# A change to a kernel

A Trainium2 kernel in raw Bass. Each change is traced through the code before it is run; then its result is given, and at the end why.

## The inputs

From the reference program:

~~~python
kernel_name = 'mk_flamingo_gated_d4_seqx_r8_a27d3c'
~~~

The reference program's inputs, by name, type and shape:

~~~text
x: float32 [32, 128, 128]
ctx_1024: float32 [32, 128, 128]
mask_BxSxS2_ff0: float32 [32, 128, 128]
mask_BxS2_ik0: int32 [32, 128]
g_xattn: float32 [4]
g_ffn: float32 [4]
L0_xattn_wq: float32 [128, 128]
L0_xattn_bq: float32 [128]
L0_xattn_wk: float32 [128, 128]
L0_xattn_bk: float32 [128]
L0_xattn_wv: float32 [128, 128]
L0_xattn_bv: float32 [128]
L0_xattn_wo: float32 [128, 128]
L0_xattn_bo: float32 [128]
L0_ffn_w1: float32 [512, 128]
L0_ffn_w2: float32 [128, 512]
L1_ffn_w_gate: float32 [512, 128]
L1_ffn_w_up: float32 [512, 128]
L1_ffn_w_down: float32 [128, 512]
L2_xattn_w_q: float32 [128, 128]
L2_xattn_w_kv: float32 [128, 16]
L2_xattn_w_concat: float32 [128, 128]
L2_ffn_switch_w: float32 [128, 8]
L2_ffn_switch_b: float32 [8]
L2_ffn_w1: float32 [8, 128, 512]
L2_ffn_b1: float32 [8, 512]
L2_ffn_w2: float32 [8, 512, 128]
L2_ffn_b2: float32 [8, 128]
L3_xattn_WQ: float32 [128, 128]
L3_xattn_WK: float32 [128, 128]
L3_xattn_WV: float32 [128, 128]
L3_xattn_WO: float32 [128, 128]
L3_ffn_W_exp: float32 [128, 512]
L3_ffn_b_exp: float32 [512]
L3_ffn_up_weights: float32 [9, 256, 2, 2]
L3_ffn_up_bias: float32 [512]
L3_ffn_down_weights: float32 [9, 256, 2, 2]
L3_ffn_W_con: float32 [512, 128]
L3_ffn_b_con: float32 [128]
L3_ffn_down_bias: float32 [128]
~~~

## The kernel

This version passes the check below. Parts that the changes do not touch are left out, as marked.

~~~python
from contextlib import ExitStack
import concourse.bass as bass
from concourse import mybir
ALU = mybir.AluOpType
ACT = mybir.ActivationFunctionType
AX = mybir.AxisListType
F32 = mybir.dt.float32
BF16 = mybir.dt.bfloat16
F16 = mybir.dt.float16
I32 = mybir.dt.int32
P = 128
NT = 32
NH, DH = 16, 8
NG, HG = 4, 4
NPART = 3
HR = 32
QT = 4
NQ = NT // QT
NP = NT // 2
HID = 512
# ... lines 21 to 23 left out
NT_PART = NT // PARTS
# ... lines 25 to 27 left out
RW = P + 1
# ... lines 29 to 36 left out
ROUTE_RING = 16
# ... lines 38 to 44 left out
SCORE_SCALE = DH ** -0.5
# ... lines 46 to 48 left out
ORDER = ["L0", "F0", "L1", "F1", "L2", "F2", "L3", "F3"]
def gated_layers(nc, A, out, q_scratch, v_scratch, o_scratch, slot_in, slot_out):
    phases = ORDER[:ORDER.index(LAST_PHASE) + 1]
    ctx = ExitStack()
    with ctx:
# ... lines 54 to 58 left out
        bank = [bank_pair[i // 2][:, i % 2, :] for i in range(8)]
        x = sb("x", [P, NT * P])
        context = sb("context", [P, NT * P])
        contextT = sb("contextT", [P, NT * P])
        k_one = sb("k_one", [P, 2, HG, QT * P])
        shared = k_one[:, :, :, :].rearrange("p b i f -> p (b i f)")
# ... lines 65 to 72 left out
        ident_bf = sb("ident_bf", [P, P], BF16)
        ident_half = sb("ident_half", [P, P], F16)
        ones = sb("ones", [P, P])
# ... lines 76 to 81 stand in the diff
        l0_T = sb("l0_T", [P, 4, P])
        bq_row = sb("bq_row", [P, P])
        bv_row = sb("bv_row", [P, P])
# ... lines 85 to 96 left out
        l2_wkv = sb("l2_wkv", [P, 2, P])
# ... lines 98 to 107 left out
        ring_homes = (context[:, 0:IN_CONTEXT * (HID + BW)].rearrange("p (n f) -> p n f", f=HID + BW),
# ... lines 109 to 119 left out
        returned = (k_one[:, 0, :, :].rearrange("p i f -> p (i f)"), context[:, 0:NT_PART * P])
        keep_home = [ap.rearrange("r (t b c) -> r t b c", b=HG, c=HR)
# ... lines 122 to 130 left out
        ident_blocks = sb("ident_blocks", [P, HR])
        ident_blocks_bf = sb("ident_blocks_bf", [P, HR], BF16)
# ... lines 133 to 147 left out
        q_one = sb("q_one", [P, 2, HG, QT * P])
        mask_f = q_one[0:NT, 0, 0:2, :].rearrange("t i f -> t (i f)")
        column_no = probs_space[:, 0:HG * P].rearrange("p (b k) -> p b k", k=P)
        slot_hid = probs_space[:, 2 * HID:4 * HID].rearrange("p (b f) -> p b f", b=2)
# ... lines 152 to 157 stand in the diff
        hid2 = hid_space[:, 2 * HID:4 * HID].rearrange("p (b f) -> p b f", b=2)
        xn_ahead = q_one[:, 1, 0:2, :].rearrange("p n (j d) -> p n j d", d=P)
        xnT_ahead = q_one[:, 1, 2:4, :]
# ... lines 161 to 163 left out
        head_of = sb("head_of", [P, NH])
        one_head = sb("one_head", [P, HG])
        max_row = sb("max_row", [P, HG])
        VALS = 2 * QT
        VW = 32
        vals = sb("vals", [P, VALS, NH, VW])
        o_heads_space = sb("o_heads", [P, 4 * P])
        nmax = sb("nmax", [P, 2, 2, NH])
# ... lines 172 to 175 left out
        o_inv = sb("o_inv", [P, NH])
# ... lines 177 to 184 left out
        bit_gate = q_one[:, 1, 0:2, :].rearrange("p n f -> p (n f)").rearrange("p (n f) -> p n f", f=HID)
# ... lines 186 to 188 left out
        at = ROUTE_RING * RW
        ring = late[:, 0:at].rearrange("p (n d) -> p n d", d=RW)
        off_max = sb("off_max", [P, NT, NE])
        logits = late[:, at:at + 2 * QT * NE].rearrange("p (b t e) -> p b t e", b=2, e=NE)
        route_a = late[:, at + 64:at + 96].rearrange("p (t e) -> p t e", e=NE)
        ranks = late[:, at + 96:at + 224].rearrange("p (b n t e) -> p b n t e", b=2, n=2, e=NE)
        starts = late[:, at + 224:at + 224 + (QT + 1) * NE].rearrange("p (t e) -> p t e", e=NE)
        dest = late[:, at + 264:at + 328].rearrange("p (b t e) -> p b t e", b=2, e=NE)
        quad_m = late[:, at + 328:at + 332]
        at += 344
        slot_of, slot_w = (late[0:1, at + i * NS_PART * (NE - 1):at + (i + 1) * NS_PART * (NE - 1)]
# ... lines 200 to 208 left out
        earlier = sb("earlier", [P, P], BF16)
        slot_space = q_one[:, 1, :, :].rearrange("p i f -> p (i f)")
# ... lines 211 to 241 left out
        def S(name):
            name = shared_name(name)[0]
            if name not in s:
                s[name] = sem(name)
            return s[name]
# ... lines 247 to 253 left out
        def live(u, n=NT):
            return not isinstance(u, int) or 0 <= u < n
# ... lines 256 to 264 left out
        def tile_of(buf, t):
            return buf[:, bass.ds(t * P, P)]
        def column(buf, t):
            return buf[:, bass.ds(t, 1)]
        def over_blocks(ap, n):
            return ap.unsqueeze(1).broadcast_to([ap.shape[0], n, ap.shape[1]])
        ATT = {"L0": dict(number=0, gate=0, lag=5), "L2": dict(number=1, gate=2, lag=2),
               "L3": dict(number=2, gate=3, lag=2)}
        SPLIT_BY_POOL = ("L0", "L3")
        X_LEAD = 10
        NORMS = {"F0": 0, "L1": NT, "F1": 2 * NT, "L2": 3 * NT, "L3": 4 * NT, "F3": 5 * NT}
# ... lines 276 to 284 left out
        def first_of(quad_no):
            return quad_no % (NQ // PARTS) == 0
# ... lines 287 to 292 left out
        def iterations(layer):
            return range(-1 - PROJECT if layer == "L0" else -X_LEAD, NT + (R_ROW - QT + 1 if layer == "L2" else ATT[layer]["lag"]))
        def quad_done(t, after):
            return (t - after) // QT if (t - after) % QT == 0 and 0 <= (t - after) // QT < NQ else None
        def quad(t, lead):
            return (t + lead) // QT if (t + lead) % QT == 0 and 0 <= t + lead < NT else None
        def past(eng, name, n):
            if n > 0:
                eng.wait_ge(S(name), n)
        def xt_bank(layer, u):
            return bank[5 if layer == "F0" and u < 3 else 6]
        def rows_in(slot):
            way, n = slot % WAYS, slot // WAYS
            return (f"q_out_slot_in{way}" if way < 2 else f"st_v_slot_in{way - 2}"), 16 * (NQ // 2 + n)
        def weights_in(slot):
            way, n = slot % WAYS, slot // WAYS
            return ((f"L0_oo_slot_w{way}", 16 * (NT // 2 + n)) if way < 2 else
                    (f"L0_v_slot_w{way - 2}", 16 * (NQ // 2 + n)))
        def rows_out(slot):
            return f"G_back{slot % OUT_RING}", 16 * (slot // OUT_RING)
        def bit_pairs(layer):
# ... lines 314 to 319 stand in the diff
        def _(sp):
            tok = "b s d -> s b d"
            def layer0_weight(i, name):
                sp.dma_start(l0_nat[:, i, :], A[name]).then_inc(S("w_l0"), 16)
            def chunk_load(c):
# ... lines 325 to 332 left out
                sp.dma_start(context[:, columns].rearrange("p (b d) -> p b d", d=P),
# ... lines 334 to 337 left out
            def row(name):
                return A[name].unsqueeze(0).broadcast_to([P, A[name].shape[0]])
            def later_weights():
                sp.dma_start(l2_wq[:, :], A["L2_xattn_w_q"]).then_inc(S("w_att"), 16)
                for i in range(2):
                    sp.dma_start(l2_wkv[:, i, :].rearrange("p (h d) -> p h d", d=DH),
                                 A["L2_xattn_w_kv"][:, i * DH:(i + 1) * DH].unsqueeze(1).broadcast_to([P, NH, DH])
# ... lines 345 to 354 left out
                sp.dma_start(up_row[:, :], A["L3_ffn_up_bias"].unsqueeze(0)).then_inc(S("w_f3"), 16)
                sp.dma_start(mask_nat[:, :], A["mask_BxS2_ik0"]).then_inc(S("keep_in"), 16)
            def l0_rows():
                for t in iterations("L0"):
                    u = t - 2
                    if live(u):
                        wait(sp, "t_on", u + 1)
                        sp.dma_start(o_scratch[u].rearrange("h i d -> i h d"),
                                     o_tok[:, u % 2, :].rearrange("i (h d) -> i h d", d=DH)
# ... lines 364 to 375 left out
                    if c is not None:
                        past(sp, "t_xt", c - 1)
                        sp.wait_ge(S(f"q_out_slot_in{c % 2}"), 16 * (c // 2 + 1))
                        sp.dma_start(row_quads[c % 2].rearrange("i j (h d) -> i (j h) d", d=DH),
# ... lines 380 to 382 left out
                    if c is not None:
                        past(sp, "t_pv", 2 * (QT * c - QT))
                        sp.wait_ge(S(f"st_v_slot_in{c % 2}"), 16 * (c // 2 + 1))
                        sp.dma_start(vals[:, c % 2 * QT:c % 2 * QT + QT, :, 0:DH].rearrange("k j h d -> k (j h) d"),
# ... lines 387 to 471 left out
            def store(t, p):
                u = t - 1
                if live(u):
                    wait(sp, done, u + 1 + before)
                    sp.dma_start(out[bass.ds(u, 1)].rearrange("u s d -> (u s) d"),
                                 tile_of(x, u)).then_inc(S("stored"), 16)
# ... lines 478 to 480 left out
        def _(pool):
# ... lines 482 to 523 left out
            def norm_of(first, n, keep_scale=False):
                at, mean2, diff2 = slice(first, first + n), twice_mean[:, 0:n], spread[:, 0:n]
# ... lines 526 to 546 left out
            pool.wait_ge(S("a_xn"), NQ)
# ... lines 548 to 605 left out
            def down_begins():
                for i in range(2):
                    pool.wait_ge(S(f"q_out_slot_in{i}"), 16 * NQ // 2)
# ... lines 609 to 662 left out
            def rounded_F1(stats_before):
                pairs, steps = bit_pairs("F1"), NP + 2
# ... lines 665 to 692 left out
            if "F2" in phases:
# ... lines 694 to 728 left out
                for s_no in range(NS):
# ... lines 730 to 737 left out
                    elif s_no == 5:
                        scatter(NQ - 2)
                    elif s_no == 7:
                        rows_of_quad(NQ - 1)
                    elif s_no == 9:
                        scatter(NQ - 1)
                    elif s_no == 11:
                        pool.wait_ge(S("t_pv"), 2 * 2 * NT)
                        pool.iota(column_no, [[-HR, HG], [1, P]], base=0, channel_multiplier=0,
# ... lines 747 to 760 left out
        def _(act):
            def row(name):
                return A[name].unsqueeze(0).broadcast_to([P, A[name].shape[0]])
# ... lines 764 to 771 left out
            def project(c):
                n = c + 1
                if live(n, NQ):
                    act.wait_ge(S("a_norm"), chunk_of(n) + 1)
                    past(act, "a_xt", n - 1)
                    for j in range(QT):
                        u = QT * n + j
                        m = act.activation(xn_ahead[:, n % 2, j, :], tile_of(x, u), ACT.Identity,
                                           bias=shift[:, u:u + 1], scale=rstd[:, u:u + 1])
                    m.then_inc(S("a_xn"), 1)
                if live(c, NQ):
                    act.wait_ge(S("a_xt"), c + 1)
                    past(act, "a_qp", 2 * (c - 1))
                    act.activation(xnT_ahead[:, c % 2, :], bank[c % 2], ACT.Copy).then_inc(S("a_xe"), 1)
                    if c < NQ // 2:
                        act.activation(contextT[:, QT * P * c:QT * P * (c + 1)], bank[2 + c % 2], ACT.Copy
                                       ).then_inc(S("a_ctxT"), 1)
            def attention(layer):
                number, own, lag = ATT[layer]["number"], layer != "L0", ATT[layer]["lag"]
                tiles, quads = number * NT, number * NQ
                own_quads = quads - NQ
                if not own:
                    act.wait_ge(S("one_head"), 1)
                def quad_bank(c):
                    return bank[2] if layer == "L2" and c == 0 else bank[5]
                def exponentials(u, g):
                    act.wait_ge(S("t_s2"), 2 * (tiles + u) + g + 1)
                    past(act, "t_pv", 2 * (tiles + u - 1) + g + 1)
                    act.activation(probs[:, 2 * g:2 * g + 2, :, :].rearrange("k g i q -> k (g i q)"),
                                   bank_pair[1][:, :, :].rearrange("k g f -> k (g f)"),
                                   ACT.Exp).then_inc(S("t_ex"), 1)
                def one_head_keys(c, i):
                    if i == 0:
# ... lines 805 to 812 stand in the diff
                    act.wait_ge(S("t_qa"), quads + c + 1)
                    act.activation(q_one[:, c % 2, i, :], q_all[:, c % 2, :], ACT.Copy, scale=one_head[:, i:i + 1]
                                   ).then_inc(S("t_q23" if i >= 2 else "t_q01"), 1)
                def iteration(t):
                    c = quad(t, 5)
                    if c is not None:
                        past(act, "t_s1", 2 * (tiles + QT * (c - 1)))
                        act.wait_ge(S("t_qp" if own else "t_xt"), (own_quads if own else 0) + c + 1)
# ... lines 821 to 839 stand in the diff
                        one_head_keys(quad(t, 3), 2)
                    if live(t):
                        exponentials(t, 0)
                    u = t - 1
                    if live(u):
                        act.wait_ge(S("t_pv"), 2 * (tiles + u) + 2)
                        past(act, "t_ut", tiles + u - 1)
                        act.activation(o_heads[:, u % 2, :], bank[4][:, 0:2 * P], ACT.Copy).then_inc(S("t_ue"), 1)
                    u, w = t - lag, t - R_XT
                    if layer == "L2" and live(w):
                        act.wait_ge(S("R_xt"), w + 1)
                    if live(u):
                        act.wait_ge(S("t_ot"), tiles + u + 1)
                        past(act, "t_yp", tiles + u - 1)
                        act.activation(oT[:, u % 2, :], bank[7][:, 0:P], ACT.Copy).then_inc(S("t_oe"), 1)
                    if layer == "L2" and live(w):
                        past(act, "R_lp", w - 1)
                        act.activation(xnT[:, w % 2, :], bank[7][:, 2 * P:3 * P], ACT.Copy).then_inc(S("R_xe"), 1)
                    c = quad(t, 6)
                    if own and c is not None:
                        act.wait_ge(S("t_xt"), quads + c + 1)
                        past(act, "t_qp", own_quads + c)
                        act.activation(xnT_quad[:, :], quad_bank(c), ACT.Copy).then_inc(S("t_xe"), 1)
                    u = t + X_LEAD
                    if own and live(u):
                        past(act, "t_xt", quads + u // QT)
                        act.wait_ge(S("norms"), NORMS[layer] + u + 1)
                        act.activation(xn_quad[:, u % QT, :], x[:, u * P:(u + 1) * P], ACT.Identity,
                                       bias=shift[:, u:u + 1], scale=rstd[:, u:u + 1]).then_inc(S("t_xn"), 1)
                    if quad(t, 4) is not None and (own or t > -3):
                        one_head_keys(quad(t, 4), 1)
                    if quad(t, 3) is not None and (own or t > -3):
                        one_head_keys(quad(t, 3), 3)
                    if layer in SPLIT_BY_POOL and quad(t, 2) is not None:
                        one_head_queries(quad(t, 2), 0)
                    if quad(t, 2) is not None:
                        one_head_queries(quad(t, 2), 2)
                    if layer in SPLIT_BY_POOL and quad(t, 1) is not None:
                        one_head_queries(quad(t, 1), 1)
                    if quad(t, 1) is not None:
# ... lines 880 to 882 left out
                    if not own:
                        project(t + PROJECT)
                return iteration
# ... lines 886 to 891 stand in the diff
                            act.wait_ge(S("bit_hp"), 2 * (pairs + u) + r + 1)
                            if gated:
                                past(act, "bit_hm", 2 * (u - 1) + r + 1)
                                g = act.activation(bit_gate[:, r, :], bank[2 * r], ACT.Silu,
                                                   scale=small[:, u % 2, 12 + r:13 + r])
                            else:
                                past(act, "bit_ht", pairs + u - 1)
                                g = act.activation(bit_hid[:, 2 * (u % 2) + r, :], bank[2 * (u % 2) + r], ACT.Gelu,
                                                   scale=small[:, u % 2, 12 + r:13 + r])
                            g.then_inc(S("bit_ge"), 1)
                    u = j + 5
                    if live(u, NP):
                        past(act, "bit_qx", pairs + u - 1)
                        act.wait_ge(S("norms"), NORMS[layer] + 2 * u + 2)
                        for n in (2 * u, 2 * u + 1):
                            m = act.activation(xn_quad[:, n % 4, :], tile_of(x, n), ACT.Identity,
                                               bias=shift[:, n:n + 1], scale=rstd[:, n:n + 1])
                        m.then_inc(S("bit_xn"), 1)
                    u = j + 4
                    if live(u, NP):
                        act.wait_ge(S("bit_xt"), pairs + u + 1)
# ... lines 913 to 918 stand in the diff
                        past(act, "bit_yp", pairs + v - 1)
                        act.activation(bit_hidT[:, v % 2, :], bank[4 + v % 2].bitcast(F16)[:, 0:2 * HID], ACT.Copy,
                                       bias=-HALF_ZERO).then_inc(S("bit_he"), 1)
                    if next_iteration is not None and j in SCALAR_BETWEEN:
                        if j == min(SCALAR_BETWEEN):
                            act.wait_ge(S("bit_qx"), 2 * NP)
# ... lines 925 to 928 left out
            iteration = attention("L0")
            for t in iterations("L0"):
# ... lines 931 to 933 left out
                if "F0" in phases and t > NT:
                    bit_ffn("F0", False, range(t - NT - 6, t - NT - 5) if t < NT + 4 else range(-2, NP))
            if "L1" in phases:
                load_table(ACT.Exp)
                def l1(t, p):
                    if live(t + 3):
                        wait(act, "L1_xt", t + 4)
                        wait(act, "L1_sp", t + 2)
                        act.activation(xnT[:, 1 - p, :], bank[1 - p][:, 0:P], ACT.Copy).then_inc(S("L1_xe"), 1)
# ... lines 943 to 949 left out
                    if live(t):
                        wait(act, "L1_tp", t + 1)
                        wait(act, "L1_pv", t - 1)
                        act.activation(oT[:, p, :], bank[4 + p][:, 0:P], ACT.Copy).then_inc(S("L1_te"), 1)
                each_tile(act, l1, lead=3)
            if "F1" in phases:
                iteration = attention("L2")
                load_table(ACT.Silu)
                bit_ffn("F1", True, range(-5, NP), iteration)
                load_table(ACT.Exp)
            if "L2" in phases:
                for t in range(-2, NT + 2):
                    iteration(t)
            if "F2" in phases:
                last_iteration = attention("L3")
                def routing_weights(part):
                    at = slice(part * NT_PART, (part + 1) * NT_PART)
                    act.wait_ge(S("R_hot"), (part + 1) * NQ // PARTS)
                    act.activation(off_max[:, at, :], off_max[:, at, :], ACT.Exp).then_inc(S("R_exp"), 1)
                routing_weights(0)
                load_table(ACT.Gelu_apprx_tanh)
                act.wait_ge(S("t_pv"), 2 * 2 * NT)
                for t in range(-2, NS):
# ... lines 973 to 976 left out
                    if live(t + 2, NS):
                        act.wait_ge(S("G_xt"), t + 3)
                        past(act, "G_hp", t + 1)
                        act.activation(slot_xT[:, t % 2, :], bank[2 + t % 2][:, 0:P], ACT.Copy
# ... lines 981 to 997 left out
            if "F3" in phases:
                def f3(t, p):
                    if live(t + 2):
                        wait(act, "F3_xt", t + 3)
                        wait(act, "F3_hp", t + 1)
                        act.activation(xnT[:, p, :], bank[4 + p][:, 0:P], ACT.Copy).then_inc(S("F3_xe"), 1)
# ... lines 1004 to 1014 left out
        def _(pe):
            pe.wait_ge(S("pool_set"), SET_IDENT)
            def fill_wait(n, b=7):
                for _ in range(n):
                    pe.matmul(bank[b], ones_bf[:, :], over_blocks(ones_bf[:, :], HG), start=True, stop=True)
# ... lines 1020 to 1023 left out
            def project(c):
                n = c + 1
                if live(n, NQ):
# ... lines 1027 to 1032 left out
                    for j in range(QT):
                        m = pe.transpose(bank[2 + n % 2][:, j * P:(j + 1) * P], tile_of(context, QT * n + j), ident[:, :])
                    m.then_inc(S("a_xt"), 1)
                if live(c, NQ):
# ... lines 1037 to 1044 left out
                    for j in range(QT):
                        m = pe.matmul(bank[7][:, j * P:(j + 1) * P], tile_of(contextT, QT * c + j),
                                      l0_T[:, 2, :], start=True, stop=True)
                    m.then_inc(S("a_qp"), 1)
                if c == 0:
                    for j in range(QT):
                        m = pe.matmul(bank[6][:, j * P:(j + 1) * P], tile_of(contextT, j), l0_T[:, 1, :],
                                      start=True, stop=True)
                    m.then_inc(S("t_kp"), 1)
            def attention(layer):
                number, own = ATT[layer]["number"], layer != "L0"
                lag, masked = ATT[layer]["lag"], layer == "L3"
                tiles, quads = number * NT, number * NQ
                own_tiles, own_quads = tiles - NT, quads - NQ
# ... lines 1059 to 1062 left out
                def quad_bank(c):
                    return bank[2] if layer == "L2" and c == 0 else bank[5]
                wq, wk, wv, wo = {
                    "L0": (None, l0_T[:, 1, :], None, l0_T[:, 3, :]),
                    "L2": (l2_wq[:, :], l2_wkv[:, 0, :], l2_wkv[:, 1, :], l2_wo[:, :]),
                    "L3": (l3_wq[:, :], l3_wkv[:, 0, :], l3_wkv[:, 1, :], l3_wo[:, :])}[layer]
                def group(buf, u, g):
# ... lines 1070 to 1075 stand in the diff
                        pe.wait_ge(S("t_q01"), 2 * (quads + u // QT + 1))
                        past(pe, "t_ex", 2 * (tiles + u) + g)
                    if live(v):
                        pe.wait_ge(S("t_qa"), quads + v // QT + 1)
                        pe.wait_ge(S("t_k1"), HG * (quads + v // QT + 1))
                        past(pe, "t_mx", 2 * (tiles + v) + (1 - f))
                    if masked:
                        for b in range(HG):
                            at = slice(HR * b, HR * b + HR)
                            for s in range(2):
                                if live(u):
                                    rows = slice(HR * (2 * g + s), HR * (2 * g + s) + HR)
                                    pe.matmul(bank[2 + s].rearrange("k (i q) -> k i q", i=HG)[:, :, at],
                                              future_rep[rows, b, :], over_blocks(keep_rep(rows, u, b), HG),
                                              start=b == 0, stop=False)
                                if live(v):
                                    rows = slice(HR * (2 * f + s), HR * (2 * f + s) + HR)
                                    pe.matmul(bank[s].rearrange("q (i k) -> q i k", i=HG)[:, :, at],
                                              past_rep[rows, b, :], over_blocks(ident_blocks_bf[rows, :], HG),
# ... lines 1095 to 1101 stand in the diff
                                          start=not masked, stop=True)
                            if s == 1:
                                m.then_inc(S("t_s1"), 1)
                    if live(v) and not live(u) and v < 2:
                        fill_wait(3 + 2 * (v == 1 and f == 0), 3)
                    if live(u):
                        pe.wait_ge(S("t_nm"), tiles + u + 1)
                        for s in range(2):
                            first = HR * (2 * g + s)
# ... lines 1111 to 1114 left out
                        if 2 * u + g < 2:
                            fill_wait(3)
                def weighted_values(u, g):
                    pe.wait_ge(S("t_ex"), 2 * (tiles + u) + g + 1)
# ... lines 1119 to 1125 stand in the diff
                    for s in range(2):
                        for j in range(HG):
                            first = VW * (2 * HG * g + 2 * j + s) - VW // 2 * s
                            m = pe.matmul(bank[4][32 * j:32 * j + 32, g * P:(g + 1) * P], v[:, first:first + VW],
                                          probs[:, 2 * g + j // 2, j % 2 * 2 + s, :], start=(g == 0 and s == 0), stop=(g == 1 and s == 1))
                    m.then_inc(S("t_pv"), 1)
                def done(n):
                    return tiles + max(0, min(n, NT))
                def iteration(t):
                    u, w = t - lag, t - R_XT
# ... lines 1136 to 1141 stand in the diff
                        pe.wait_ge(S("stats"), NT * 5)
                    if masked and t == -2:
# ... lines 1144 to 1146 left out
                    if not own and t == -2:
                        pe.wait_ge(S("a_qv"), 2 * NQ)
# ... lines 1149 to 1153 left out
                    if layer == "L2":
# ... lines 1155 to 1175 left out
                    if not own and t == CON_AT:
                        pe.wait_ge(S("w_con"), 16)
                        pe.wait_ge(S("t_kn"), quads + (t + 4) // QT + 1)
# ... lines 1179 to 1182 left out
                        pe.wait_ge(S("con_T"), 1)
                    c = quad(t, 6)
# ... lines 1185 to 1200 stand in the diff
                                      start=True, stop=True).then_inc(S("t_kp"), 1)
                        else:
                            pe.wait_ge(S("a_ctxT"), c + 1)
                            for j in range(QT):
                                m = pe.matmul(bank[5][:, j * P:(j + 1) * P], tile_of(contextT, QT * c + j), wk,
                                              start=True, stop=True)
                            m.then_inc(S("t_kp"), 1)
# ... lines 1208 to 1234 left out
                    if layer == "L2" and c is not None:
# ... lines 1236 to 1240 left out
                    c = quad(t, 6)
                    if own and c is not None:
# ... lines 1243 to 1256 stand in the diff
            def quantised_weights(layer, gated):
                for i in (0, 1, 2):
                    if i == 1 and not gated:
# ... lines 1260 to 1262 left out
                    for c in range(NC):
                        m = pe.transpose(bank[i][:, :].bitcast(BF16)[:, c * P:(c + 1) * P],
                                         quant_bf[:, i, c * P:(c + 1) * P] if gated else
                                         quant_bf0[:, i // 2, c * P:(c + 1) * P], ident_bf[:, :])
                    m.then_inc(S("wqT"), 1)
                pe.wait_ge(S("wqT_out"), 2 if not gated else 5)
            def bit_ffn(layer, gated, steps, next_iteration=None):
                pairs = bit_pairs(layer)
                for j in steps:
                    u = j + 3
                    if live(u, NP):
                        pe.wait_ge(S("bit_xe"), pairs + u + 1)
                        for r in range(2):
                            xT = xqT_bf[:, u % 2, r * P:(r + 1) * P]
                            if gated:
# ... lines 1278 to 1280 left out
                            else:
                                past(pe, "bit_ge", 2 * (pairs + u - 2) + r + 1)
                                m = pe.matmul(bank[2 * (u % 2) + r], xT, ffn_wT[:, 0, :], start=True, stop=True)
                            m.then_inc(S("bit_hp"), 1)
                    v = j + 1
# ... lines 1286 to 1291 stand in the diff
                                m = pe.matmul(bank[7][:, r * P:(r + 1) * P], bit_hidT[:, v % 2, at:at + P],
                                              ffn_wT[:, 2, c * P:(c + 1) * P], start=(c == 0), stop=(c == NC - 1))
                        m.then_inc(S("bit_yp"), 1)
                    u = j + 4
# ... lines 1296 to 1301 stand in the diff
                        m.then_inc(S("bit_xt"), 1)
                    v = j + 2
                    if live(v, NP):
                        pe.wait_ge(S("bit_hq"), pairs + v + 1)
                        past(pe, "bit_he", pairs + v - 1)
                        for r in range(2):
                            for c in range(NC):
                                at = r * HID + c * P
                                m = pe.transpose(bank[4 + v % 2].bitcast(F16)[:, at:at + P],
# ... lines 1311 to 1313 left out
                    if next_iteration is not None and j in TENSOR_BETWEEN:
                        for t in TENSOR_BETWEEN[j]:
                            next_iteration(t)
            iteration = attention("L0")
            for t in iterations("L0"):
# ... lines 1319 to 1322 left out
                if "F0" in phases and t > NT:
                    bit_ffn("F0", False, range(t - NT - 5, t - NT - 4) if t < NT + 4 else range(-1, NP))
            if "L1" in phases:
                def l1(t, p):
# ... lines 1327 to 1330 left out
                    if live(t + 2):
                        wait(pe, "L1_xe", t + 3)
                        wait(pe, "L1_sm", t + 1)
                        pe.matmul(bank[2 + p][:, 0:P], xnT[:, p, :], tile_of(contextT, t + 2), start=True,
# ... lines 1335 to 1339 left out
                    if live(t - 1):
                        wait(pe, "L1_te", t)
                        wait(pe, "L1_res", t - 2)
                        pe.matmul(bank[7 - p][:, 0:P], oT[:, 1 - p, :], tile_of(context, t - 1), start=True,
                                  stop=True).then_inc(S("L1_pv"), 1)
                each_tile(pe, l1, lead=3)
            if "F1" in phases:
                pe.wait_ge(S("L1_res"), NT)
                quantised_weights("F1", True)
                iteration = attention("L2")
                bit_ffn("F1", True, range(-4, NP), iteration)
            if "L2" in phases:
                for t in range(-2, NT + 2):
                    iteration(t)
                    if t >= NT:
                        pe.wait_ge(S("t_mx"), 2 * 2 * NT)
# ... lines 1356 to 1362 stand in the diff
                    if t == NS_PART:
                        pe.wait_ge(S("R_slots"), 2)
                    if 0 <= t < NS:
                        expert[t] = pe.value_load(expert_int[0:1, t:t + 1], min_val=0, max_val=NE - 1)
                def last_weights():
                    pe.wait_ge(S("mask_f"), 1)
                    pe.wait_ge(S("R_cnt"), NQ)
# ... lines 1370 to 1377 left out
                for t in range(-2, NS + 1):
# ... lines 1379 to 1384 left out
                    if t == -2:
                        fill_wait(6, 0)
# ... lines 1387 to 1417 left out
            if "L3" in phases:
                for t in range(-2, iterations("L3").stop):
                    last_iteration(t)
            if "F3" in phases:
                pe.wait_ge(S("t_mx"), 2 * 3 * NT)
                pe.wait_ge(S("bf_step"), 12 * STAGES)
                fill_wait(6)
# ... lines 1425 to 1457 left out
        def _(dve):
# ... lines 1459 to 1489 left out
            dve.sem_inc(S("one_head"), 1)
# ... lines 1491 to 1501 left out
            def project(c):
# ... lines 1503 to 1515 left out
                if c == 0:
                    dve.wait_ge(S("t_kp"), 1)
                    dve.tensor_tensor(k_all[:, 0, :].rearrange("p (j d) -> p j d", d=P),
                                      bank[6].rearrange("p (j d) -> p j d", d=P), over_blocks(bk_row[:, :], QT),
                                      ALU.add).then_inc(S("t_kn"), 1)
                    chunk_stats(3)
            def attention(layer):
                number, own = ATT[layer]["number"], layer != "L0"
                lag, gate = ATT[layer]["lag"], ATT[layer]["gate"]
                tiles, quads = number * NT, number * NQ
# ... lines 1526 to 1531 left out
                def one_head_queries(c, i):
                    if i == 0:
                        past(dve, "t_s2", 2 * (tiles + QT * (c - 1)))
                        dve.wait_ge(S("t_qa"), quads + c + 1)
# ... lines 1536 to 1539 left out
                def iteration(t):
# ... lines 1541 to 1546 left out
                    if not own and c is not None and c > 0:
                        past(dve, "t_s2", 2 * (tiles + QT * (c - 1)))
                        dve.wait_ge(S("t_kp"), quads + c + 1)
                        dve.tensor_tensor(k_all[:, c % 2, :].rearrange("p (j d) -> p j d", d=P),
                                          bank[5].rearrange("p (j d) -> p j d", d=P), over_blocks(bk_row[:, :], QT),
                                          ALU.add).then_inc(S("t_kn"), 1)
# ... lines 1553 to 1582 left out
                    if live(t - 1):
# ... lines 1584 to 1586 left out
                        dve.reciprocal(o_inv[:, :], sums[:, :, DH]).then_inc(S("t_inv"), 1)
# ... lines 1588 to 1642 left out
            def mask_rows():
# ... lines 1644 to 1646 left out
                dve.tensor_copy(mask_f[:, P:(1 + HG) * P].rearrange("t (b n j) -> t b n j", b=HG, j=HR),
                                mask_f[:, 0:P].rearrange("t (b j) -> t b j", j=HR).unsqueeze(2)
                                .broadcast_to([NT, HG, HG, HR])).then_inc(S("mask_f"), 1)
# ... lines 1650 to 1673 left out
            def bit_ffn(layer, gated, steps):
                pairs = bit_pairs(layer)
                for j in steps:
                    u, v = j + 4, j + 2
                    a, b = live(u, NP), live(v, NP)
                    top, whole, inv, scale = (small[:, j % 2, i:i + 4] for i in (0, 4, 8, 12))
                    cols = slice(0 if a else 2, 4 if b else 2)
                    if a:
                        dve.wait_ge(S("bit_xn"), pairs + u + 1)
                        s_top = step(dve.tensor_reduce(top[:, 0:2], xn_quad[:, 2 * (u % 2):2 * (u % 2) + 2, :], AX.X,
                                                       ALU.max, apply_absolute_value=True))
                    if live(j, NP):
                        dve.wait_ge(S("bit_yp"), pairs + j + 1)
# ... lines 1687 to 1690 left out
                    if b and gated:
                        past(dve, "bit_ht", pairs + v - 1)
                        for r in range(2):
                            dve.wait_ge(S("bit_ge"), 2 * (pairs + v) + r + 1)
# ... lines 1695 to 1697 left out
                    if b:
                        if gated:
                            dve.wait_ge(S("bit_hm"), 2 * v + 2)
                        else:
                            dve.wait_ge(S("bit_ge"), 2 * (pairs + v) + 2)
                        s_top = step(dve.tensor_reduce(top[:, 2:4], bit_hid[:, 2 * (v % 2):2 * (v % 2) + 2, :], AX.X,
                                                       ALU.max, apply_absolute_value=True))
                    if live(j, NP):
                        dve.wait_ge(S("bit_res"), 2 * (pairs + j) + 1)
# ... lines 1707 to 1711 left out
                    if live(j, NP):
                        dve.wait_ge(S("bit_res"), 2 * (pairs + j) + 2)
# ... lines 1714 to 1782 left out
            def slot_table(part, step):
                of_part = slice(part * NS_PART, (part + 1) * NS_PART)
                local = slot_no[0:1, 0:NS_PART]
                if step == 0:
                    dve.wait_ge(S("R_start"), (part + 1) * NQ // PARTS)
# ... lines 1788 to 1819 left out
            if "F2" in phases:
                def gates_of(part):
                    at = slice(part * NT_PART, (part + 1) * NT_PART)
# ... lines 1823 to 1854 left out
                def add_returned(first, last):
                    part = first // NT_PART
                    for t in range(first, last):
                        at = (t - part * NT_PART) * P
# ... lines 1859 to 1943 left out
~~~

## The check

Each version is built for the chip and then run in the instruction-level simulator with its race detector on. The run must end, and the outputs must be finite and agree with the reference within bounds. A version can fail by a data race, a semaphore race, a deadlock, NaN or inf, wrong values, a read of memory that it has not written, or a refusal by the build. The simulator fills memory that was never written with NaN and refuses most reads of bytes that still belong to an earlier tile. The race detector takes semaphore waits and drains, with what follows from them, as order. Queue order serves between TensorE's matmuls and transposes, except in the row-tile case below; on another engine it does not order a compute instruction's write after an earlier compute instruction's read, whatever the distance. It also counts as data races, when nothing orders them, two engines on one PSUM bank and 32-partition quadrant, reads included; two matmuls from different row tiles of one tiling mode into one bank and quadrant; and two Pool instructions in which different Q7 cores both read or both write the same 16 partitions, the cores being counted from each operand's start partition. A wait on an engine's compute instruction covers its earlier compute instructions. Most reads of SBUF or PSUM bytes last written under another tensor's name are refused, padding included.

## Change 1, to the kernel above

~~~diff
--- before.py
+++ after.py
@@ -76,6 +76,7 @@
         gates = sb("gates", [P, 8])
         loaded = sb("loaded", [P, 1])
         tgate = sb("tgate", [P, 8])
+        shared_keys = context
         probs_space = sb("probs_space", [P, NH * P])
         probs = probs_space[:, :].rearrange("k (g i q) -> k g i q", g=NG, i=HG)
         l0_nat = probs_space[:, 0:4 * P].rearrange("p (n d) -> p n d", d=P)
@@ -152,6 +153,7 @@
         slot_xT = xn[:, :, :]
         q_all = sb("q_all", [P, 2, QT * P])
         k_all = sb("k_all", [P, 2, QT * P])
+        shared_values = k_all[:, 1, 0:NT * DH]
         hid_space = q_one[:, 0, :, :].rearrange("p i f -> p (i f)")
         hid_bf_space = q_one[:, 1, :, :].rearrange("p i f -> p (i f)").bitcast(BF16)
         hid = hid_space[:, 0:2 * HID].rearrange("p (b f) -> p b f", b=2)
@@ -314,6 +316,7 @@
             return NP if layer == "F1" else 0
         def low_halves(ap):
             return ap.bitcast(F16).rearrange("p (f two) -> p two f", two=2)[:, 0, :]
+        KEYS_BEFORE = {"L0": 0, "L3": NQ + NP}
         SET_IDENT, SET_VALS = 5, 9
         block = ctx.enter_context(nc.Block())
         @block.sync
@@ -805,8 +808,9 @@
                         past(act, "t_s1", 2 * (tiles + QT * (c - 1)))
                         if layer == "L3" and c == 0:
                             act.wait_ge(S("B_res"), NT_PART)
-                        act.wait_ge(S("t_kn"), quads + c + 1)
-                    act.activation(k_one[:, c % 2, i, :], k_all[:, c % 2, :], ACT.Copy, scale=one_head[:, i:i + 1]
+                        act.wait_ge(S("t_kn"), NQ + 2 * c + 2 if layer == "L2" else KEYS_BEFORE[layer] + c + 1)
+                    keys = shared_keys[:, QT * P * c:QT * P * (c + 1)] if layer == "L2" else k_all[:, c % 2, :]
+                    act.activation(k_one[:, c % 2, i, :], keys, ACT.Copy, scale=one_head[:, i:i + 1]
                                    ).then_inc(S("t_k1"), 1)
                 def one_head_queries(c, i):
                     past(act, "t_s2", 2 * (tiles + QT * (c - 1)))
@@ -821,19 +825,25 @@
                         act.activation(q_all[:, c % 2, :], quad_bank(c), ACT.Copy, scale=SCORE_SCALE
                                        ).then_inc(S("t_qa"), 1)
                     c = quad(t, 4)
-                    if own and c is not None:
+                    if layer == "L3" and c is not None:
                         past(act, "t_s2", 2 * (tiles + QT * (c - 1)))
-                        act.wait_ge(S("t_kp"), quads + c + 1)
+                        act.wait_ge(S("t_kp"), NQ + c + 1)
                         act.activation(k_all[:, c % 2, :], quad_bank(c), ACT.Copy).then_inc(S("t_kn"), 1)
                     if not own and t == -6:
                         for i in range(HG):
                             one_head_keys(0, i)
                     c = quad(t, 2)
-                    if own and c is not None:
-                        act.wait_ge(S("t_vp"), own_quads + c + 1)
+                    if layer == "L3" and c is not None:
+                        act.wait_ge(S("t_vp"), c + 1)
                         past(act, "t_pv", 2 * (tiles + QT * (c - 1)))
                         act.activation(vals[:, c % 2 * QT:c % 2 * QT + QT, :, 0:DH].rearrange("k j h d -> k (j h) d"),
                                        quad_bank(c).rearrange("k (f d) -> k f d", d=DH), ACT.Copy).then_inc(S("t_ve"), 1)
+                    if layer == "L2" and c is not None:
+                        act.wait_ge(S("t_ve"), 1)
+                        past(act, "t_pv", 2 * (tiles + QT * (c - 1)))
+                        act.activation(vals[:, c % 2 * QT:c % 2 * QT + QT, :, 0:DH],
+                                       shared_values[:, QT * DH * c:QT * DH * (c + 1)].rearrange("k (j d) -> k j d", d=DH)
+                                       .unsqueeze(2).broadcast_to([P, QT, NH, DH]), ACT.Copy).then_inc(S("t_ve"), 1)
                     if quad(t, 4) is not None and (own or t > -3):
                         one_head_keys(quad(t, 4), 0)
                     if quad(t, 3) is not None and (own or t > -3):
@@ -886,6 +896,10 @@
             def bit_ffn(layer, gated, steps, next_iteration=None):
                 pairs = bit_pairs(layer)
                 for j in steps:
+                    if gated and live(j, NP):
+                        act.wait_ge(S("bit_yp"), pairs + j + 1)
+                        act.activation(shared_keys[:, 2 * P * j:2 * P * (j + 1)], bank[7][:, 2 * P:4 * P], ACT.Copy
+                                       ).then_inc(S("t_kn"), 1)
                     u = j + 3
                     if live(u, NP):
                         for r in range(2):
@@ -913,6 +927,9 @@
                         past(act, "bit_hp", 2 * (pairs + u - 1))
                         act.activation(xqT_bf[:, u % 2, :], xt_bank(layer, u).bitcast(F16)[:, 0:2 * P], ACT.Copy,
                                        bias=-HALF_ZERO).then_inc(S("bit_xe"), 1)
+                        if gated and u == NP - 1:
+                            act.activation(shared_values, bank[6][:, 2 * P:2 * P + NT * DH], ACT.Copy
+                                           ).then_inc(S("t_ve"), 1)
                     v = j + 2
                     if live(v, NP):
                         act.wait_ge(S("bit_ht"), pairs + v + 1)
@@ -1070,6 +1087,8 @@
                     at = slice(u % QT * P, u % QT * P + P)
                     rows = slice(HR * g, HR * g + HR)
                     return buf[rows, u // QT % 2, at] if len(buf.shape) == 3 else buf[rows, u // QT % 2, :, at]
+                def keys_of(u, g):
+                    return tile_of(shared_keys, u)[HR * g:HR * g + HR, :] if layer == "L2" else group(k_all, u, g)
                 def pair_of_scores(u, g, v, f):
                     if live(u):
                         pe.wait_ge(S("t_q23"), 2 * (quads + u // QT + 1))
@@ -1095,7 +1114,7 @@
                                               start=b == 0, stop=False)
                     for s in range(2):
                         if live(u):
-                            pe.matmul(bank[2 + s], group(k_all, u, 2 * g + s), group(q_one, u, 2 * g + s),
+                            pe.matmul(bank[2 + s], keys_of(u, 2 * g + s), group(q_one, u, 2 * g + s),
                                       start=not masked, stop=False)
                         if live(v):
                             m = pe.matmul(bank[s], group(q_all, v, 2 * f + s), group(k_one, v, 2 * f + s),
@@ -1119,7 +1138,7 @@
                     if g == 0:
                         past(pe, "t_ue", tiles + u)
                         if own:
-                            pe.wait_ge(S("t_ve"), own_quads + u // QT + 1)
+                            pe.wait_ge(S("t_ve"), 1 + own_quads + u // QT + 1)
                         else:
                             pe.wait_ge(S(f"L0_v_slot_w{u // QT % 2}"), 16 * (u // QT // 2 + 1))
                     v = vals[:, u % VALS, :, :].rearrange("k h c -> k (h c)")
@@ -1136,6 +1155,7 @@
                     routed = layer == "L2" and live(w)
                     if layer == "L2" and t == -6:
                         pe.wait_ge(S("bit_ge"), 2 * 2 * NP)
+                        pe.wait_ge(S("t_ve"), 1)
                     if layer == "L2" and t == -3:
                         pe.wait_ge(S("bit_hm"), 2 * NP)
                     if layer == "L2" and t == 0:
@@ -1185,16 +1205,20 @@
                     if c is not None:
                         if own:
                             pe.wait_ge(S("t_xn"), own_tiles + QT * (c + 1))
-                            past(pe, "t_ve", own_quads + c)
                         else:
                             pe.wait_ge(S(f"L0_q{c % 2}"), 16 * (c // 2 + 1))
-                        past(pe, "t_kn", quads + c)
+                        if layer == "L2":
+                            past(pe, "t_qa", quads + c)
+                        else:
+                            past(pe, "t_kn", KEYS_BEFORE[layer] + c)
+                        if layer == "L3":
+                            past(pe, "t_ve", 1 + own_quads + c)
                         for j in range(QT):
                             m = pe.transpose(quad_bank(c)[:, j * P:(j + 1) * P],
                                              (xn_quad if own else row_quads[c % 2])[:, j, :], ident[:, :])
                         m.then_inc(S("t_xt"), 1)
                     c = quad(t, 5)
-                    if c is not None and (own or c > 0):
+                    if c is not None and layer != "L2" and (own or c > 0):
                         pe.wait_ge(S("t_qa"), quads + c + 1)
                         if own:
                             pe.matmul(quad_bank(c), wk, contextT[:, QT * P * c:QT * P * (c + 1)],
@@ -1243,14 +1267,14 @@
                         pe.wait_ge(S("t_xe"), own_quads + c + 1)
                         pe.matmul(quad_bank(c), wq, xnT_quad[:, :], start=True, stop=True).then_inc(S("t_qp"), 1)
                     c = quad(t, 3)
-                    if own and c is not None:
-                        pe.wait_ge(S("t_kn"), quads + c + 1)
+                    if layer == "L3" and c is not None:
+                        pe.wait_ge(S("t_kn"), KEYS_BEFORE[layer] + c + 1)
                         for j in range(QT):
                             m = pe.matmul(quad_bank(c)[:, j * P:(j + 1) * P], tile_of(contextT, QT * c + j), wv,
                                           start=True, stop=True)
                         m.then_inc(S("t_vp"), 1)
-                        if layer == "L2" and c == 0:
-                            fill_wait(8, 3)
+                    if layer == "L2" and c == 0:
+                        fill_wait(8, 3)
                     if not own:
                         project(t + PROJECT)
                 return iteration
@@ -1286,6 +1310,10 @@
                     if live(v, NP):
                         pe.wait_ge(S("bit_he"), pairs + v + 1)
                         past(pe, "bit_res", 2 * (pairs + v))
+                        if gated:
+                            past(pe, "t_kn", NQ + v)
+                            pe.matmul(bank[7][:, 2 * P:4 * P], l2_wkv[:, 0, :], contextT[:, 2 * P * v:2 * P * (v + 1)],
+                                      start=True, stop=True)
                         for r in range(2):
                             for c in range(NC):
                                 at = r * HID + c * P
@@ -1296,6 +1324,10 @@
                     if live(u, NP):
                         pe.wait_ge(S("bit_qx"), pairs + u + 1)
                         past(pe, "bit_xe", pairs + u)
+                        if gated:
+                            for n in (2 * u, 2 * u + 1):
+                                pe.matmul(bank[6][:, 2 * P + n * DH:2 * P + (n + 1) * DH], tile_of(contextT, n),
+                                          l2_wkv[:, 1, 0:DH], start=True, stop=True)
                         for r in range(2):
                             m = pe.transpose(xt_bank(layer, u).bitcast(F16)[:, r * P:(r + 1) * P],
                                              low_halves(xq[:, 2 * (u % 2) + r, :]), ident_half[:, :])
@@ -1356,7 +1388,7 @@
                         fill_wait(4, 0)
             if "F2" in phases:
                 last_iteration = attention("L3")
-                pe.wait_ge(S("t_ve"), NQ)
+                pe.wait_ge(S("t_ve"), NQ + 1)
                 w2 = moe_w2[:, :, :, :].rearrange("f e c d -> f (e c d)")
                 expert = {}
                 def load_expert(t):
~~~

### Trace

1. Hunks in order.
- Names: `shared_keys = context` ([P, NT*P]); `shared_values = k_all[:, 1, 0:NT * DH]` (256 columns); `KEYS_BEFORE` counts for t_kn.
- ScalarE `one_head_keys`: L2 reads context columns 512c..512c+511, waiting for t_kn at NQ+2c+2.
- ScalarE iteration: the k_all and vals copies out of PSUM are kept for L3; L2 copies vals from `shared_values`.
- ScalarE `bit_ffn`, gated: bank[7] columns 256..511 go to `shared_keys`, +1 t_kn per step; at u = NP-1, bank[6] columns 256..511 go to `shared_values`, +1 t_ve.
- TensorE: `keys_of`; t_ve counts raised by one; a t_ve wait at t = -6; the quad transposes wait on t_qa for L2; the wk and wv projections are dropped for L2.
- TensorE `bit_ffn`, gated: a key matmul into bank[7] columns 256..511; two value matmuls per step into bank[6].
- TensorE F2: `t_ve` raised from NQ to NQ+1.

2. Counts of t_kn. L0 gives NQ = 8. F1 gives one per pair, NP = 16, so 24. L3 starts at 24 = NQ + NP, which `KEYS_BEFORE["L3"]` states. In L2, quad c needs tiles 4c..4c+3, which are pairs 2c and 2c+1. That needs 8 + 2c + 2: 10 for c=0, 18 for c=4, 24 for c=7. These agree.

3. Counts of t_ve. F1 gives 1, L2 gives 8, L3 gives 8. `weighted_values` for L2 has own_quads = 0 and waits 1 + 0 + u//4 + 1, so 2 for u=0, after the first vals copy. L3 starts from 9, and the F2 wait is NQ+1 = 9. t_kp gets 8 from L0 (c=0 in `project`, 1..7 in the iteration), none from L2, so L3 waits NQ + c + 1. t_vp starts at 0 for L3, and `c + 1` fits. No count hangs here.

4. New operands. The key matmul has stationary l2_wkv[:, 0, :] (128 columns) and moving contextT columns 256v..256v+255, giving 256 fp32 columns. bank[7] holds keys in 256..511 and y in 0..255, so it is one bank, full. The value matmuls write 8 columns each at 256 + 8n, and n=31 ends at 512. Both fit in a bank.

5. Does a y matmul destroy the keys in the same bank? The order on TensorE is the key matmul (start and stop), then the y groups. The Trainium skill's PSUM page says a first matmul clears the bits over the bank, not the data. The key group is complete, so its values survive, and y accumulates in its own columns. The same holds for the values in bank[6], where transposes follow in 0..127 fp32 columns.

6. Who reads bank[7], and when? TensorE, for v = j+1:
`past(pe, "bit_res", 2 * (pairs + v))`, `past(pe, "t_kn", NQ + v)`, the key matmul, the y matmuls, `m.then_inc(S("bit_yp"), 1)`.
So TensorE waits for both readers before refilling: t_kn stands for ScalarE's copy and bit_res for the y result. With v=0 the t_kn wait is 8, with v=7 it is 15, with v=15 it is 23. Overwriting is closed.

7. Are those two readers ordered against each other? ScalarE at step j:
`act.wait_ge(S("bit_yp"), pairs + j + 1)` and then the copy from `bank[7][:, 2 * P:4 * P]`.
VectorE at step j: `dve.wait_ge(S("bit_yp"), pairs + j + 1)`, then left-out lines 1687-1690, then `dve.wait_ge(S("bit_res"), 2 * (pairs + j) + 1)`. y lies in bank[7] columns 0..255 and bit_res frees it for TensorE. Pool cannot read PSUM, and no printed ScalarE line reads those columns, so VectorE must do it. The exact instruction is not printed.
With j=0 and pairs=16, both start on bit_yp = 17. Both touch bank[7] on all 128 partitions. Different columns do not help: the PSUM page counts a ScalarE read with a VectorE read in one bank and quadrant as a collision.

8. Could some other semaphore order them? VectorE's remaining waits in step j on ScalarE's work are `bit_xn` at pairs + j + 5, which ScalarE raises at its step j-1 (u = j'+5), and `bit_ge` for v = j+2, raised at step j-1 (u = j'+3). Both precede ScalarE's step-j copy. `bit_hm` and `bit_res` for the pair do not stand for that copy either. t_kn, raised by it, appears in no changed VectorE line, and the diff has no VectorE hunk. In the other direction, ScalarE's step j opens with the new copy, whose only wait is bit_yp. Its step j-1 waits concern earlier work: the last, `bit_xn`'s `past(act, "bit_qx", pairs + u - 1)`, covers a quantisation on Pool, and `bit_ht` for v = j+1 needs VectorE work of its step j-1. None of them covers the y read of step j. For j=7 both start on bit_yp = 24; for j=15 both start on 32. The pair is unordered at every step.

9. bank[6]. TensorE at step u waits `past(pe, "bit_xe", pairs + u)`, so ScalarE's transposed read of u-1 is finished before the value matmuls. At u=15 the `shared_values` copy follows the bit_xe copy on ScalarE, after bit_xt = 32, which covers all value matmuls. The next writer comes behind `pe.wait_ge(S("t_ve"), 1)`, which stands at t = -6. That place is closed.

10. context and k_all. L1 reads context as its values; `pe.wait_ge(S("L1_res"), NT)` precedes F1 on TensorE, and the first key copy follows bit_yp, so that is ordered. `ring_homes` also maps context, and its loads stand in left-out lines, as does the wait for l2_wkv's load; neither can be judged. In L2 the shared_values half of k_all is untouched by other printed writers until L3's c=1 copy. That copy comes after `past(act, "t_s2", 2 * tiles)`, which is 128 for L3. L2 already needed its vals copies before its products, so the earlier reads are covered.

11. Row tiles of `keys_of`. Rows HR*g..HR*g+31 match `group(q_one, ...)`; the output banks 2 and 3 are as before, one row group per bank. Nothing new arises there.

12. Weighing. Counts, shapes and refills hold. The key copy and the y read meet in bank[7] from the first F1 pair, with the same semaphore value releasing both engines and nothing between them. The forecast is a data race by PSUM bank conflict. The reuse of context by `ring_homes` is a lesser, unseen risk of the same class. What remains uncertain of the bank[7] conflict is the left-out VectorE lines.

Verdict before the run: it fails with a data race (chance of passing: 7 in 100).

### Result

The version failed with a data race.

~~~text
PsumBankConflict: PSUM bank conflict (core 0): Activation READ(bank67) and the earlier DVE READ(bank67) both use PSUM bank 7, partitions 0-31, and nothing orders them: the earlier instruction is DVE instruction #753 and engine Activation is only synchronized with DVE instructions through #750.
Prior Instruction I-19708 : DVE TensorScalarPtr out=[dt.float32@x_set+128:[[4096, 128], [1, 128]]] in=[dt.float32@bank67_set+640:[[1024, 128], [1, 128]], dt.float32@small_set+15:[[40, 128], [1, 1]], dt.float32@x_set+128:[[4096, 128], [1, 128]]] op0=AluOpType.mult reverse0=False op1=AluOpType.add reverse1=False apply_transpose=False is_tensor_scalar_addr=False is_scalar_tensor_tensor=True is_tensor_tensor_scan=False negate_second_output=False  update:S[bit_res]++1
Current Instruction I-4659 : ACT Activation wait:S[bit_yp]>=17 out=[dt.float32@context_set:[[4096, 128], [1, 256]]] in=[dt.float32@bank67_set+768:[[1024, 128], [1, 256]], 0, 1, 0] func=ActivationFunctionType.Copy  update:S[t_kn]++1
~~~

## Trying a fix

Steps 7 and 8 of the trace already found this fault. At j = 0, `bit_yp` = 17 releases Activation I-4659, and nothing orders it after DVE #753, whose `bit_res` increment frees bank 7. This repair makes the key copy wait for the pair's second `bit_res`.

~~~diff
--- before.py
+++ after.py
@@ -899,4 +899,5 @@
                     if gated and live(j, NP):
                         act.wait_ge(S("bit_yp"), pairs + j + 1)
+                        act.wait_ge(S("bit_res"), 2 * (pairs + j) + 2)
                         act.activation(shared_keys[:, 2 * P * j:2 * P * (j + 1)], bank[7][:, 2 * P:4 * P], ACT.Copy
                                        ).then_inc(S("t_kn"), 1)
~~~

The wait is for 34 at j = 0 and 64 at j = 15, so both y reads precede the key copy, and TensorE still waits for `bit_res` and `t_kn` before refilling bank 7. ScalarE already needs `bit_hm` of pair j + 2 later in the same step, so a cycle is unlikely. The main risk is hidden: left-out loads into `context` through `ring_homes` may overlap keys that are still live in L2. Chance of passing: 72 in 100.

The patched version passed the check.

The check passed, which confirms the added wait at every step from j=0 to j=15; the patched version was not run on a chip. The patch cures the fault and keeps the change, giving up the overlap of the key copy with VectorE's y reads. The forecast's "ScalarE already needs `bit_hm` of pair j + 2" holds as a direct wait only up to j=12, since `live(u, NP)` with u = j+3 fails later. Its `ring_homes` risk rested on left-out lines.

## Why change 1 failed

Two engines using one PSUM bank and quadrant need an order, even read against read. Before the change no printed ScalarE line in `bit_ffn` read bank 7, so the handover between TensorE and VectorE was enough there. The PSUM page measures overlapping ScalarE and VectorE reads of one bank and quadrant as `PSUM_COLLISION` with wrong data, disjoint columns included, so a chip is harmed when the reads overlap; that was not run.

The trace in hindsight. Steps 7 and 8 decided it. Step 7 is false in "no printed ScalarE line reads those columns": `act.activation(oT[:, u % 2, :], bank[7][:, 0:P], ACT.Copy)` reads columns 0 to 127 in `attention`. Its deduction of VectorE as reader rested on left-out lines, and the message confirms it. Step 11 is false in "one row group per bank": bank 2 takes row groups 0 and 2 over g, and bank 3 takes 1 and 3, with `past(pe, "t_ex", 2 * (tiles + u) + g)` between. Step 8 is wrong to call the `bit_qx` wait the last: the `bit_ht` and `bit_yp` waits follow it in the same ScalarE step, though neither covers the y read of step j. Step 9 does not name bank 6's next writer. The doubt of step 10 about `ring_homes` stayed open until the patched version, which reuses `context` too, ran with no clash reported. The failing run shows the conflict at j=0 alone; the patched run went through the later steps.

To carry over. When a change adds an access to spare columns of a PSUM bank, list every other engine that reads or writes that bank and quadrant, and find what orders each against the new access; disjoint columns and two reads still need an order.
